# A change to a kernel

A Trainium2 kernel in Tile. Each change is traced through the code before it is run; then its result is given, and at the end why.

## The inputs

From the reference program:

~~~python
kernel_name = 'mk_seq_preln_d2_jaxref_r8_d271b7'
~~~

The reference program's inputs, by name, type and shape:

~~~text
L0_attn_u: float32 [8, 512, 128]
L0_attn_W_in: float32 [128, 128]
L0_attn_W_out: float32 [128, 128]
L0_attn_Wp: float32 [384, 128]
L0_attn_bp: float32 [384]
L0_attn_alpha_log: float32 [128]
L0_attn_delta_bias: float32 [128]
L0_attn_log_gamma: float32 []
L0_ffn_W: float32 [8, 128, 128]
L0_ffn_b: float32 [8, 128]
L0_ffn_logits: float32 [8]
L0_ffn_u: float32 [8]
L1_attn_ln_g: float32 [128]
L1_attn_ln_b: float32 [128]
L1_attn_w_qkvb: float32 [128, 512]
L1_attn_b_qkvb: float32 [512]
L1_attn_w_out: float32 [128, 128]
L1_attn_b_out: float32 [128]
L1_ffn_w_router: float32 [128, 8]
L1_ffn_w1: float32 [8, 128, 512]
L1_ffn_b1: float32 [8, 512]
L1_ffn_w2: float32 [8, 512, 128]
L1_ffn_b2: float32 [8, 128]
~~~

## The kernel

This version passes the check below.

~~~python
from contextlib import ExitStack
import concourse.bass as bass
import concourse.tile as tile
from concourse import mybir
from concourse.masks import make_identity
from concourse._compat import with_exitstack
F32 = mybir.dt.float32
U32 = mybir.dt.uint32
I32 = mybir.dt.int32
AF = mybir.ActivationFunctionType
ALU = mybir.AluOpType
AX = mybir.AxisListType
P = 128
NH = 16
DH = 8
TC = 64
QT = TC // 4
BL = 4
NR = 2 * DH
NE = 8
NHB = 4
SQUARINGS = 24
GROUPS = (2, 2, 2, 1, 1)
TINY = 1e-30
LN_EPS = 1e-5
NORM_EPS = 1e-6
EPS_A = 1e-4
EPS = 1e-12
@with_exitstack
def seq_kernel(
    ctx: ExitStack,
    tc: tile.TileContext,
    u: bass.AP,
    W_in: bass.AP,
    W_out: bass.AP,
    Wp: bass.AP,
    bp: bass.AP,
    alpha_log: bass.AP,
    delta_bias: bass.AP,
    log_gamma: bass.AP,
    ffn_W: bass.AP,
    ffn_b: bass.AP,
    ffn_logits: bass.AP,
    ffn_u: bass.AP,
    ln_g: bass.AP,
    ln_b: bass.AP,
    w_qkvb: bass.AP,
    b_qkvb: bass.AP,
    w_out: bass.AP,
    b_out: bass.AP,
    w_router: bass.AP,
    w1: bass.AP,
    b1: bass.AP,
    w2: bass.AP,
    b2: bass.AP,
    out: bass.AP,
):
    nc = tc.nc
    B, T, D = u.shape
    NT = TC // QT
    NG = T // TC
    N = B * TC
    NB = N // BL
    QN = B * QT
    QB = QT // BL
    CH = [i for i, n in enumerate(GROUPS) for _ in range(n)]
    assert len(CH) == NG
    MAXT = max(GROUPS) * NT
    def blocks_of(n):
        return (2 * n * N - NE) // P + NE
    MAXB = blocks_of(max(GROUPS))
    const = ctx.enter_context(tc.tile_pool(name="const", bufs=1))
    pipe = ctx.enter_context(tc.tile_pool(name="pipe", bufs=1))
    small = ctx.enter_context(tc.tile_pool(name="small", bufs=2))
    scanp = ctx.enter_context(tc.tile_pool(name="scan", bufs=3))
    dram = ctx.enter_context(tc.tile_pool(name="dram", bufs=2, space=bass.MemoryType.DRAM))
    tables = ctx.enter_context(tc.tile_pool(name="tables", bufs=1, space=bass.MemoryType.DRAM))
    ps_mm = ctx.enter_context(tc.tile_pool(name="ps_mm", bufs=2, space=bass.MemoryType.PSUM))
    ps_st = ctx.enter_context(tc.tile_pool(name="ps_st", bufs=1, space=bass.MemoryType.PSUM))
    ps_h = ctx.enter_context(tc.tile_pool(name="ps_h", bufs=2, space=bass.MemoryType.PSUM))
    ps_o = ctx.enter_context(tc.tile_pool(name="ps_o", bufs=2, space=bass.MemoryType.PSUM))
    def ctile(shape, name, dtype=F32):
        return const.tile(shape, dtype, tag=name, name=name)
    def ptile(shape, tag, bufs=1, dtype=F32):
        return pipe.tile(shape, dtype, tag=tag, name=tag, bufs=bufs)
    def stile(shape, tag, dtype=F32):
        return small.tile(shape, dtype, tag=tag, name=tag)
    def gtile(shape, tag, dtype=F32):
        return small.tile(shape, dtype, tag=tag, name=tag, bufs=1)
    def mm_tile():
        return ps_mm.tile([P, N], F32, tag="mm", name="mm")
    def ph_tile():
        return ps_h.tile([P, N], F32, tag="ph", name="ph")
    def po_tile():
        return ps_o.tile([P, N], F32, tag="po", name="po")
    def of_sequence(tile_, g, dram_):
        for b in range(B):
            yield (
                tile_[b * QT : (b + 1) * QT],
                dram_[b, g * TC : (g + 1) * TC, :].rearrange("(q t) d -> t q d", t=QT),
            )
    def load_x(g):
        x = ptile([P, NT, D], "x")
        for dst, src in of_sequence(x, g, u):
            nc.sync.dma_start(dst, src)
        return x
    w_both = ptile([P, 2, P], "hid", 3)
    nc.sync.dma_start(w_both[:, 0, :], W_in)
    nc.sync.dma_start(w_both[:, 1, :], W_out)
    first_x = load_x(0)
    wp_raw = ptile([P, 3, D], "hid", 3)
    nc.sync.dma_start(wp_raw, Wp.rearrange("(c p) d -> p c d", p=P))
    R_BP, R_AL, R_DB, R_G, R_B, R_QKVB, R_B1 = 0, 3, 4, 5, 6, 7, 11
    n_rows = R_B1 + NE * NHB
    rows = ptile([n_rows, P], "hid", 3)
    nc.scalar.dma_start(rows[R_BP : R_BP + 3], bp.rearrange("(c p) -> c p", p=P))
    for r, v in ((R_AL, alpha_log), (R_DB, delta_bias), (R_G, ln_g), (R_B, ln_b)):
        nc.scalar.dma_start(rows[r : r + 1], v.rearrange("(c p) -> c p", p=P))
    nc.scalar.dma_start(rows[R_QKVB : R_QKVB + 4], b_qkvb.rearrange("(c p) -> c p", p=P))
    nc.scalar.dma_start(rows[R_B1:], b1.rearrange("e (c p) -> (e c) p", p=P))
    lg_col = ctile([P, 1], "lg_col")
    nc.scalar.dma_start(lg_col, log_gamma.to_broadcast([P, 1]))
    pick = ctile([P, 2, NE], "pick")
    nc.scalar.dma_start(pick[:, 0, :], ffn_logits.partition_broadcast(P))
    nc.scalar.dma_start(pick[:, 1, :], ffn_u.partition_broadcast(P))
    wqkvb = ctile([P, 4 * P], "wqkvb")
    nc.sync.dma_start(wqkvb, w_qkvb)
    wo = ctile([P, P], "wo")
    nc.sync.dma_start(wo, w_out)
    wr = ctile([P, NE], "wr")
    nc.sync.dma_start(wr, w_router)
    b2_sb = ctile([NE, D], "b2_sb")
    nc.sync.dma_start(b2_sb, b2)
    bout_bc = ctile([P, D], "bout_bc")
    nc.sync.dma_start(bout_bc, b_out.partition_broadcast(P))
    w2_sb = ctile([P, NE, NHB, D], "w2_sb")
    for h in range(2):
        e = slice(h * NE // 2, (h + 1) * NE // 2)
        nc.sync.dma_start(w2_sb[:, e], w2[e].rearrange("e (c p) o -> p e c o", p=P))
    ident = ctile([P, P], "ident")
    make_identity(nc, ident)
    ones = ctile([P, P], "ones")
    nc.vector.memset(ones, 1.0)
    mhalf = ctile([P, NT], "mhalf")
    nc.vector.memset(mhalf, -0.5)
    eps_col = ctile([P, 1], "eps_col")
    nc.vector.memset(eps_col, EPS)
    head_ones = ctile([P, P], "head_ones")
    nc.gpsimd.memset(head_ones, 1.0)
    for base_, step in ((0, 1), (DH - 1, -1)):
        nc.gpsimd.affine_select(
            out=head_ones.rearrange("p (h i) -> p h i", i=DH),
            in_=head_ones.rearrange("p (h i) -> p h i", i=DH),
            pattern=[[-DH * step, NH], [0, DH]],
            compare_op=ALU.is_ge,
            fill=0.0,
            base=base_,
            channel_multiplier=step,
        )
    iota8i = ctile([P, NE], "iota8i", U32)
    nc.gpsimd.iota(iota8i, pattern=[[1, NE]], base=0, channel_multiplier=0)
    iota8 = ctile([P, NE], "iota8")
    nc.vector.tensor_copy(iota8, iota8i)
    before_ones = ctile([P, P], "before_ones")
    nc.gpsimd.memset(before_ones, 1.0)
    nc.gpsimd.affine_select(
        out=before_ones,
        in_=before_ones,
        pattern=[[1, P]],
        compare_op=ALU.is_gt,
        fill=0.0,
        base=0,
        channel_multiplier=-1,
    )
    iotabi = ctile([P, MAXB + 1], "iotabi", U32)
    nc.gpsimd.iota(iotabi, pattern=[[1, MAXB + 1]], base=0, channel_multiplier=0)
    iotab = ctile([P, MAXB + 1], "iotab")
    nc.vector.tensor_copy(iotab, iotabi)
    thresholds = ctile([P, MAXT], "thresholds")
    nc.vector.tensor_scalar_mul(thresholds, iotab[:, 0:MAXT], float(P))
    follows = ctile([P, NE, MAXT], "follows")
    nc.vector.memset(follows, 1.0)
    nc.vector.memset(follows[:, :, 0:1], 0.0)
    iotapi = ctile([P, 1], "iotapi", U32)
    nc.gpsimd.iota(iotapi, pattern=[[0, 1]], base=0, channel_multiplier=1)
    iotap = ctile([P, 1], "iotap")
    nc.vector.tensor_copy(iotap, iotapi)
    st = [ps_st.tile([P, N], F32, tag=f"st{i}", name=f"st{i}") for i in range(2)]
    NS = DH * B * (BL + 1)
    def terms(n):
        return st[n % 2][:, 0:NS].rearrange("p (jb s) -> p jb s", s=BL + 1)
    def w_of(n):
        return st[n % 2][:, NS : NS + B * BL].rearrange("p (b t) -> p b t", t=BL)
    u_16 = st[1][:, NS + B * BL : NS + 5 * B * BL].rearrange("p (b t) -> p b t", b=B)
    nc.vector.memset(st[0], 0.0)
    nc.vector.memset(st[1], 0.0)
    t_mats = []
    for i in range(2):
        t_mats.append(ctile([P, NB, BL * BL], f"tmat{i}"))
        nc.gpsimd.memset(t_mats[i], 0.0)
    so = ctile([P, 26 * QN], "so")
    qk_planes, upds = [], []
    for i in range(2):
        qk_planes.append(ctile([P, BL, N], f"qkp{i}"))
        nc.gpsimd.memset(qk_planes[i], 0.0)
        upds.append(ctile([P, BL + QN], f"upd{i}"))
        nc.vector.memset(upds[i][:, 0:BL], 0.0)
    decay = ctile([P, B, TC + 1], "decay")
    nc.vector.memset(decay[:, :, 0:1], 0.0)
    wT = ctile([P, 5, P], "wT")
    pw = mm_tile()
    for c in range(3):
        nc.tensor.transpose(pw[:, c * P : (c + 1) * P], wp_raw[:, c, :], ident)
    nc.tensor.transpose(pw[:, 3 * P : 4 * P], w_both[:, 0, :], ident)
    nc.vector.tensor_copy(wT[:, 0:4, :], pw.rearrange("p (c k) -> p c k", k=P))
    pr = mm_tile()
    nc.tensor.transpose(pr[:, 0:P], w_both[:, 1, :], ident)
    nc.tensor.transpose(pr[:, P : P + n_rows], rows, ident[:n_rows, :n_rows])
    nc.vector.tensor_copy(wT[:, 4, :], pr[:, 0:P])
    cols = ctile([P, n_rows], "cols")
    nc.vector.tensor_copy(cols, pr[:, P : P + n_rows])
    def col(r):
        return cols[:, r : r + 1]
    FW = NHB * P + NHB
    w1b_dram = tables.tile([NE * P, FW], F32, tag="w1b_dram", name="w1b_dram")
    nc.sync.dma_start(w1b_dram[:, 0 : NHB * P], w1.rearrange("e d f -> (e d) f"))
    nc.sync.dma_start(
        w1b_dram[:, NHB * P :].rearrange("(e p) c -> p e c", p=P),
        cols[:, R_B1:].rearrange("p (e c) -> p e c", c=NHB),
    )
    dbias = ctile([P, 1], "dbias")
    nc.vector.tensor_add(dbias, col(R_BP), col(R_DB))
    nbq = ctile([P, 1], "nbq")
    nc.vector.tensor_scalar_mul(nbq, col(R_QKVB), -1.0)
    def softplus(dst, absx, relux):
        nc.scalar.activation(absx, absx, AF.Exp, scale=-1.0)
        nc.scalar.activation(absx, absx, AF.Ln, bias=1.0)
        nc.gpsimd.tensor_add(dst, absx, relux)
    nalpha = ctile([P, 1], "nalpha")
    sp_a = ctile([P, 2], "sp_a")
    nc.scalar.preload_act_table_set("natural_log_exp_and_others")
    nc.scalar.activation(sp_a[:, 0:1], col(R_AL), AF.Abs)
    nc.vector.tensor_scalar_max(sp_a[:, 1:2], col(R_AL), 0.0)
    softplus(nalpha, sp_a[:, 0:1], sp_a[:, 1:2])
    nc.vector.tensor_scalar_mul(nalpha, nalpha, -1.0)
    pk = ctile([P, 6], "pk")
    sc = ctile([P, NE], "sc")
    ex = ctile([P, NE], "ex")
    nc.vector.tensor_reduce(pk[:, 0:1], pick[:, 0, :], AX.X, ALU.max)
    nc.vector.tensor_scalar_sub(sc, pick[:, 0, :], pk[:, 0:1])
    nc.scalar.activation(ex, sc, AF.Exp)
    nc.vector.tensor_reduce(pk[:, 1:2], ex, AX.X, ALU.add)
    nc.scalar.activation(pk[:, 2:3], pk[:, 1:2], AF.Ln)
    nc.vector.tensor_scalar_sub(sc, sc, pk[:, 2:3])
    nc.scalar.activation(ex, pick[:, 1, :], AF.Ln)
    nc.scalar.activation(ex, ex, AF.Ln, scale=-1.0)
    nc.vector.tensor_sub(sc, sc, ex)
    top = ctile([P, 8], "top")
    topi = ctile([P, 8], "topi", U32)
    nc.vector.max(out=top, in_=sc)
    nc.vector.max_index(out=topi, in_max=top, in_values=sc)
    nc.vector.tensor_copy(pk[:, 3:4], topi[:, 0:1])
    nc.vector.scalar_tensor_tensor(pk[:, 4:5], pk[:, 3:4], float(D), iotap, ALU.mult, ALU.add)
    w_row = ctile([P, 1], "w_row", U32)
    nc.vector.tensor_copy(w_row, pk[:, 4:5])
    b_row = ctile([P, 1], "b_row", U32)
    nc.vector.tensor_copy(b_row, topi[:, 0:1])
    wsel = ctile([P, D], "wsel")
    bsel = ctile([P, D], "bsel")
    for dst, src, row in (
        (wsel, ffn_W.rearrange("e d f -> (e d) f"), w_row),
        (bsel, ffn_b, b_row),
    ):
        nc.gpsimd.indirect_dma_start(
            out=dst[:, :],
            out_offset=None,
            in_=src,
            in_offset=bass.IndirectOffsetOnAxis(ap=row[:, :1], axis=0),
        )
    sp = ctile([P, 24], "sp")
    smax, rmax, tr0, rtr, sums, lam, sig = (sp[:, i : i + 2] for i in (0, 2, 4, 6, 8, 12, 14))
    nc.vector.tensor_reduce(smax, w_both, AX.X, ALU.max, apply_absolute_value=True)
    pm = ph_tile()
    nc.tensor.transpose(pm[0:2, 0:P], smax, ident)
    diag = ctile([2, 4], "diag")
    nc.vector.tensor_reduce(diag[:, 0:1], pm[0:2, 0:P], AX.X, ALU.max)
    nc.vector.tensor_scalar(diag[:, 2:4], ident[0:2, 0:2], diag[:, 0:1], None, ALU.mult)
    pm = ph_tile()
    nc.tensor.matmul(pm[:, 0:2], lhsT=ones[0:2, :], rhs=diag[:, 2:4], start=True, stop=True)
    nc.vector.tensor_scalar_max(smax, pm[:, 0:2], TINY)
    nc.vector.reciprocal(rmax, smax)
    a0 = ptile([P, 2, P], "x3T")
    sq_tmp = ptile([P, 2, P], "yb")
    def over_both(v):
        return v.unsqueeze(2).to_broadcast([P, 2, P])
    def trace_of(dst, src, masks):
        nc.vector.tensor_mul(sq_tmp, src, masks)
        part = stile([P, 2], "part")
        nc.vector.tensor_reduce(part, sq_tmp, AX.X, ALU.add)
        pt = ph_tile()
        nc.tensor.matmul(pt[:, 0:2], lhsT=ones, rhs=part, start=True, stop=True)
        nc.vector.tensor_scalar_max(dst, pt[:, 0:2], TINY)
    def squared(src):
        pq = ph_tile()
        for i in range(2):
            nc.tensor.matmul(
                pq[:, i * P : (i + 1) * P], lhsT=src[:, i, :], rhs=src[:, i, :], start=True, stop=True
            )
        return pq[:, 0 : 2 * P].rearrange("p (i k) -> p i k", k=P)
    eye_both = ident.unsqueeze(1).to_broadcast([P, 2, P])
    cur = ptile([P, 2, P], "xbT", 2)
    nc.vector.tensor_mul(cur, w_both, over_both(rmax))
    for step in range(SQUARINGS + 1):
        sq = squared(cur)
        cur = a0 if step == 0 else ptile([P, 2, P], "xbT", 2)
        if step % 3 == 0:
            nc.vector.tensor_copy(cur, sq)
            trace_of(tr0 if step == 0 else rtr, cur, eye_both)
            nc.vector.reciprocal(rtr, tr0 if step == 0 else rtr)
            nc.vector.tensor_mul(cur, cur, over_both(rtr))
        else:
            nc.vector.tensor_copy(cur, sq)
    trace_of(sums, cur, a0)
    trace_of(rtr, cur, eye_both)
    nc.vector.reciprocal(rtr, rtr)
    nc.vector.tensor_mul(lam, sums, rtr)
    nc.vector.tensor_mul(lam, lam, tr0)
    half = ctile([P, 2], "half")
    nc.vector.memset(half, 0.5)
    nc.gpsimd.tensor_tensor(sig, lam, half, ALU.pow)
    nc.gpsimd.tensor_mul(sig, sig, smax)
    nc.gpsimd.tensor_scalar_max(sig, sig, 1.0)
    gain = ctile([P, 1], "gain")
    nc.gpsimd.tensor_mul(gain, sig[:, 0:1], sig[:, 1:2])
    nc.vector.reciprocal(gain, gain)
    nc.scalar.activation(lg_col, lg_col, AF.Exp)
    nc.gpsimd.tensor_mul(gain, gain, lg_col)
    def statistics(src, part):
        st = stile([P, NT, 6], "st" + part)
        mv = stile([P, NT, 2], "mv" + part)
        for i in range(NT):
            nc.vector.bn_stats(st[:, i, :], src[:, i, :])
            nc.vector.bn_aggr(mv[:, i, :], st[:, i, :])
        rstd = stile([P, NT], "rstd" + part)
        nc.gpsimd.tensor_scalar_add(rstd, mv[:, :, 1], LN_EPS)
        nc.gpsimd.tensor_tensor(rstd, rstd, mhalf, ALU.pow)
        return mv, rstd
    def normalised(src, mv, rstd, part, bufs=1):
        shift = stile([P, NT], "shift" + part)
        nc.vector.scalar_tensor_tensor(shift, mv[:, :, 0], -1.0, rstd, ALU.mult, ALU.mult)
        xn = ptile([P, NT, D], "xn" + part, bufs)
        for i in range(NT):
            nc.scalar.activation(
                xn[:, i, :], src[:, i, :], AF.Identity, bias=shift[:, i : i + 1], scale=rstd[:, i : i + 1]
            )
        return xn
    def transposed(xn, psum=mm_tile):
        pt = psum()
        for i in range(NT):
            nc.tensor.transpose(pt[:, i * P : (i + 1) * P], xn[:, i, :], ident)
        return pt
    def project(weights, xT):
        pt = mm_tile()
        nc.tensor.matmul(pt, lhsT=weights, rhs=xT, start=True, stop=True)
        return pt
    def tokens_out(xT, weights, psum=mm_tile):
        pt = psum()
        for i in range(NT):
            nc.tensor.matmul(
                pt[:, i * P : (i + 1) * P], lhsT=xT[:, i * P : (i + 1) * P], rhs=weights, start=True, stop=True
            )
        return pt.rearrange("p (i d) -> p i d", d=D)
    def over_tiles(v):
        return v.unsqueeze(1).to_broadcast([P, NT, D])
    z_prev = None
    def ssm(x):
        nonlocal z_prev
        mv, rstd = statistics(x, "a")
        xT = ptile([P, N], "xT")
        nc.scalar.copy(xT, transposed(normalised(x, mv, rstd, "a")))
        pd = project(wT[:, 0, :], xT)
        t1 = ptile([P, N], "a1")
        t2 = ptile([P, N], "a2")
        nc.vector.tensor_scalar(t2, pd, dbias, 0.0, ALU.add, ALU.max)
        nc.scalar.preload_act_table_set("natural_log_exp_and_others")
        nc.scalar.activation(t1, pd, AF.Abs, bias=dbias)
        softplus(t1, t1, t2)
        nc.scalar.activation(t1, t1, AF.Exp, scale=nalpha)
        nc.vector.tensor_scalar_min(t1, t1, 1.0 - EPS_A)
        tb = ptile([P, N], "a3")
        nc.scalar.activation(tb, project(wT[:, 1, :], xT), AF.Tanh, bias=col(R_BP + 1))
        tcc = ptile([P, N], "a4")
        nc.scalar.activation(tcc, project(wT[:, 2, :], xT), AF.Tanh, bias=col(R_BP + 2))
        a2 = ptile([P, N], "a5")
        nc.scalar.activation(a2, t1, AF.Square)
        r = ptile([P, N], "a6")
        nc.scalar.activation(r, tb, AF.Square)
        p = ptile([P, N], "a7")
        nc.scalar.activation(p, tcc, AF.Square)
        nc.gpsimd.tensor_add(p, p, a2)
        nc.gpsimd.tensor_mul(a2, a2, r)
        d = t2
        nc.vector.tensor_sub(d, p, r)
        nc.vector.tensor_mul(d, d, d)
        nc.vector.scalar_tensor_tensor(d, a2, 4.0, d, ALU.mult, ALU.add)
        nc.scalar.activation(d, d, AF.Ln, bias=eps_col)
        nc.scalar.activation(d, d, AF.Exp, scale=0.5)
        nc.gpsimd.tensor_add(p, p, r)
        nc.vector.tensor_add(p, p, d)
        nc.vector.tensor_scalar(p, p, 0.5, EPS, ALU.mult, ALU.add)
        nc.vector.tensor_scalar_max(p, p, 1.0)
        nc.scalar.activation(p, p, AF.Ln)
        nc.scalar.activation(p, p, AF.Exp, scale=-0.5)
        def by_quarter(v):
            return v.rearrange("p (q b t) -> p q b t", b=B, t=QT)
        def steps_of(v):
            return v.rearrange("p b (q t) -> p q b t", t=QT)
        nc.vector.tensor_mul(steps_of(decay[:, :, 1:]), by_quarter(t1), by_quarter(p))
        nc.gpsimd.tensor_mul(tb, tb, p)
        nc.gpsimd.tensor_mul(tcc, tcc, p)
        drive = ptile([P, B, TC + 1], "drive")
        pu = project(wT[:, 3, :], xT)
        nc.vector.tensor_mul(steps_of(drive[:, :, 1:]), by_quarter(tb), by_quarter(pu))
        z = ptile([P, B, TC + 1], "z")
        if z_prev is None:
            nc.vector.memset(drive[:, :, 0:1], 0.0)
        else:
            nc.vector.tensor_copy(drive[:, :, 0:1], z_prev[:, :, TC : TC + 1])
        nc.vector.tensor_tensor_scan(
            z.rearrange("p b t -> p (b t)"),
            decay.rearrange("p b t -> p (b t)"),
            drive.rearrange("p b t -> p (b t)"),
            0.0,
            ALU.mult,
            ALU.add,
        )
        z_prev = z
        nc.gpsimd.tensor_mul(by_quarter(r), by_quarter(tcc), steps_of(z[:, :, 0:TC]))
        x1 = ptile([P, NT, D], "x1")
        nc.vector.scalar_tensor_tensor(x1, tokens_out(r, wT[:, 4, :]), gain, x, ALU.mult, ALU.add)
        return x1
    def linear(x1):
        mv, rstd = statistics(x1, "a")
        xT = ptile([P, N], "xT")
        nc.vector.tensor_copy(xT, transposed(normalised(x1, mv, rstd, "a")))
        x1b = ptile([P, NT, D], "a3")
        nc.gpsimd.tensor_add(x1b, x1, over_tiles(bsel))
        x2 = ptile([P, NT, D], "x2", 2)
        nc.vector.tensor_add(x2, tokens_out(xT, wsel), x1b)
        return x2
    def by_block(v):
        return v.rearrange("p (k t) -> p k t", t=BL)
    def delta_in(g, x2):
        mv, rstd = statistics(x2, "b")
        rstd2 = stile([P, NT], "rstd2")
        nc.gpsimd.tensor_mul(rstd2, rstd, rstd)
        nc.gpsimd.tensor_mul(rstd2, rstd2, mv[:, :, 1])
        nc.gpsimd.tensor_scalar_add(rstd2, rstd2, LN_EPS)
        nc.gpsimd.tensor_tensor(rstd2, rstd2, mhalf, ALU.pow)
        xin = normalised(x2, mv, rstd, "b")
        xh = ptile([P, NT, D], "xh")
        for i in range(NT):
            nc.scalar.mul(xh[:, i, :], xin[:, i, :], rstd2[:, i : i + 1])
        base = ptile([P, NT, D], "base", 2)
        nc.gpsimd.tensor_add(base, x2, xin)
        nc.gpsimd.tensor_add(base, base, over_tiles(bout_bc))
        nT = ptile([P, N], "b1")
        nc.scalar.activation(nT, transposed(xh), AF.Identity, bias=col(R_B), scale=col(R_G))
        kn = ptile([P, N], "kn")
        n2 = ptile([P, N], "b2")
        pk_ = project(wqkvb[:, P : 2 * P], nT)
        nc.scalar.activation(kn, pk_, AF.Identity, bias=col(R_QKVB + 1))
        nc.scalar.activation(n2, pk_, AF.Square, bias=col(R_QKVB + 1))
        pn = project(head_ones, n2)
        nc.vector.tensor_scalar_max(n2, pn, NORM_EPS * NORM_EPS)
        nc.scalar.activation(n2, n2, AF.Ln)
        nc.scalar.activation(n2, n2, AF.Exp, scale=-0.5)
        nc.gpsimd.tensor_mul(kn, kn, n2)
        qn = ptile([P, N], "qn")
        nc.scalar.activation(qn, project(wqkvb[:, 0:P], nT), AF.Identity, bias=nbq, scale=-1.0)
        beta = ptile([P, N], "beta")
        nc.scalar.activation(beta, project(wqkvb[:, 3 * P : 4 * P], nT), AF.Sigmoid, bias=col(R_QKVB + 3))
        vals = ptile([P, N], "vals")
        nc.scalar.activation(
            vals, project(wqkvb[:, 2 * P : 3 * P], nT), AF.Identity, bias=col(R_QKVB + 2)
        )
        scratch = dram.tile([2, NT, P, QN], F32, tag="scratch", name="scratch")
        for x, src in enumerate((qn, kn)):
            nc.sync.dma_start(
                scratch[x].rearrange("q p c -> p q c"), src.rearrange("p (q c) -> p q c", c=QN)
            )
        kb, qb, bb = by_block(kn), by_block(qn), by_block(beta)
        pa, pb, pc, pd = (ptile([P, N], t) for t in ("b3", "b4", "b2", "b5"))
        nc.gpsimd.tensor_mul(pa, qn, kn)
        pb, pc, pd = by_block(pb), by_block(pc), by_block(pd)
        nc.gpsimd.tensor_mul(pd[:, :, 0:3], kb[:, :, 1:4], kb[:, :, 0:3])
        nc.gpsimd.tensor_mul(pd[:, :, 3:4], kb[:, :, 3:4], kb[:, :, 0:1])
        nc.gpsimd.tensor_mul(pc[:, :, 2:4], kb[:, :, 2:4], kb[:, :, 0:2])
        nc.gpsimd.tensor_mul(pc[:, :, 0:2], qb[:, :, 2:4], kb[:, :, 0:2])
        nc.gpsimd.tensor_mul(pb[:, :, 0:3], qb[:, :, 1:4], kb[:, :, 0:3])
        nc.gpsimd.tensor_mul(pb[:, :, 3:4], qb[:, :, 3:4], kb[:, :, 0:1])
        tm = t_mats[g % 2]
        planes = qk_planes[g % 2]
        flat = lambda v: v.rearrange("p k t -> p (k t)")
        a1 = ptile([P, NB, 4], "b6")
        an = ptile([P, NB, 4], "b1")
        a2, n2_ = an[:, :, 0:2], an[:, :, 2:4]
        ps = by_block(project(head_ones, flat(pd)))
        nc.scalar.copy(a1, ps)
        ps = by_block(project(head_ones, flat(pc)))
        nc.scalar.copy(a2, ps[:, :, 2:4])
        nc.scalar.copy(by_block(planes[:, 1, :])[:, :, 2:4], ps[:, :, 0:2])
        nc.scalar.mul(tm[:, :, 0 : BL * BL : BL + 1], bb, -1.0)
        nc.gpsimd.tensor_mul(a1[:, :, 0:3], a1[:, :, 0:3], bb[:, :, 1:4])
        nc.gpsimd.tensor_mul(a1[:, :, 3:4], a1[:, :, 3:4], bb[:, :, 3:4])
        nc.gpsimd.tensor_mul(a2, a2, bb[:, :, 2:4])
        nc.gpsimd.tensor_mul(tm[:, :, 4:15:5], a1[:, :, 0:3], bb[:, :, 0:3])
        nc.gpsimd.tensor_mul(n2_, a1[:, :, 1:3], a1[:, :, 0:2])
        nc.gpsimd.tensor_sub(n2_, a2, n2_)
        nc.gpsimd.tensor_mul(tm[:, :, 8:14:5], n2_, bb[:, :, 0:2])
        nc.gpsimd.tensor_mul(a2[:, :, 1:2], a2[:, :, 1:2], a1[:, :, 0:1])
        nc.gpsimd.tensor_mul(n2_[:, :, 0:1], n2_[:, :, 0:1], a1[:, :, 2:3])
        nc.gpsimd.tensor_sub(a1[:, :, 3:4], a1[:, :, 3:4], a2[:, :, 1:2])
        nc.gpsimd.tensor_sub(a1[:, :, 3:4], a1[:, :, 3:4], n2_[:, :, 0:1])
        nc.gpsimd.tensor_mul(tm[:, :, 12:13], a1[:, :, 3:4], bb[:, :, 0:1])
        nc.scalar.copy(planes[:, 3, :], project(head_ones, pa))
        ps = by_block(project(head_ones, flat(pb)))
        nc.scalar.copy(by_block(planes[:, 2, :])[:, :, 1:4], ps[:, :, 0:3])
        nc.scalar.copy(by_block(planes[:, 0, :])[:, :, 3:4], ps[:, :, 3:4])
        return scratch, vals, base
    n_block = 0
    def delta_rule(g, scratch, vals, base):
        nonlocal n_block
        tm = t_mats[g % 2].rearrange("p (q b k) s -> p q b k s", q=NT, b=B)
        x3 = ptile([P, NT, D], "x3", 2)
        for q in range(NT):
            cols_q = slice(q * QN, (q + 1) * QN)
            kq = scanp.tile([P, NR * QN], F32, tag="kq", name="kq")
            odd = q % 2
            xq, xk = odd, 1 - odd
            q0, w0, v0 = ((0, 9, 17), (18, 8, 8))[odd]
            for x, src in ((xq, scratch[0, q]), (xk, scratch[1, q])):
                spread = bass.AP(src.tensor, src.offset, [[DH * QN, NH], [0, DH], [1, DH * QN]])
                nc.sync.dma_start(kq[:, x * DH * QN : (x + 1) * DH * QN], spread)
            nc.sync.dma_start(so[:, v0 * QN : (v0 + 1) * QN], vals[:, cols_q])
            kq_v = kq.rearrange("p (x jb t) -> p x jb t", x=2, t=QT)
            kq_k = kq_v[:, xk].rearrange("p (j b) t -> p j b t", b=B)
            so_0 = so[:, 9 * odd * QN : 9 * odd * QN + 1]
            so_v = bass.AP(
                so_0.tensor,
                so_0.offset,
                [list(so_0.ap[0]), [9 * QN, 2], [QT, DH * B], [1, QT]],
            )
            so_r = so[:, w0 * QN : (w0 + 9) * QN].rearrange("p (r b t) -> p b t r", b=B, t=QT)
            for k in range(QB):
                n = n_block
                n_block += 1
                ts = slice(k * BL, (k + 1) * BL)
                sum_n, w = terms(n), w_of(n)
                u4 = u_16[:, :, ts]
                state = sum_n[:, :, BL].unsqueeze(1).unsqueeze(3).to_broadcast([P, 2, DH * B, BL])
                nc.vector.tensor_mul(so_v[:, :, :, ts], kq_v[:, :, :, ts], state)
                nc.vector.tensor_reduce(w, so_r[:, :, ts, :], AX.X, ALU.add)
                prod = scanp.tile([P, B, BL, BL], F32, tag="prod", name="prod", bufs=1)
                nc.vector.tensor_mul(
                    prod,
                    tm[:, q, :, k, :].rearrange("p b (t s) -> p b t s", s=BL),
                    w.unsqueeze(2).to_broadcast([P, B, BL, BL]),
                )
                nc.vector.tensor_reduce(u4, prod, AX.X, ALU.add)
                nc.vector.tensor_mul(
                    sum_n[:, :, 0:BL].rearrange("p (j b) t -> p j b t", b=B),
                    kq_k[:, :, :, ts],
                    u4.unsqueeze(1).to_broadcast([P, DH, B, BL]),
                )
                nc.vector.tensor_reduce(terms(n + 1)[:, :, BL], sum_n, AX.X, ALU.add)
            with tc.high_priority():
                upd = upds[odd]
                nc.scalar.copy(upd[:, BL:].rearrange("p (b t) -> p b t", b=B), u_16)
                mine = qk_planes[g % 2][:, :, cols_q]
                before_ = upd[:, 1:2]
                shifted = bass.AP(
                    before_.tensor, before_.offset, [list(before_.ap[0]), [1, BL], [1, QN]]
                )
                nc.gpsimd.tensor_mul(mine, mine, shifted)
                pt = po_tile()[:, 0:D]
                for j in range(DH):
                    nc.tensor.matmul(
                        pt, lhsT=so[:, (q0 + j) * QN : (q0 + j + 1) * QN], rhs=wo, start=(j == 0), stop=False
                    )
                for d in range(BL):
                    nc.tensor.matmul(pt, lhsT=mine[:, d, :], rhs=wo, start=False, stop=(d == BL - 1))
                nc.vector.tensor_add(x3[:, q, :], pt, base[:, q, :])
        return x3
    def route(g, x3, group):
        mv, rstd = statistics(x3, "e")
        x3n = normalised(x3, mv, rstd, "e", 2)
        x3T = ptile([P, N], "x3T")
        nc.vector.tensor_copy(x3T, transposed(x3n, po_tile))
        pl = po_tile()
        for i in range(NT):
            nc.tensor.matmul(
                pl[:, i * NE : (i + 1) * NE], lhsT=x3T[:, i * P : (i + 1) * P], rhs=wr, start=True, stop=True
            )
        pl = pl[:, 0 : NT * NE].rearrange("p (i e) -> p i e", e=NE)
        def over_experts(v):
            return v.unsqueeze(2).to_broadcast([P, NT, NE])
        stat = stile([P, NT], "stat")
        prob = stile([P, NT, NE], "prob")
        nc.vector.tensor_reduce(stat, pl, AX.X, ALU.max)
        nc.vector.tensor_sub(prob, pl, over_experts(stat))
        nc.scalar.activation(prob, prob, AF.Exp)
        nc.vector.tensor_reduce(stat, prob, AX.X, ALU.add)
        nc.vector.reciprocal(stat, stat)
        nc.vector.tensor_mul(prob, prob, over_experts(stat))
        best = small.tile([P, NT, 8], F32, tag="best", name="best", bufs=4)
        besti = stile([P, NT, 8], "besti", U32)
        bestf = stile([P, NT, 8], "bestf")
        for i in range(NT):
            nc.vector.max(out=best[:, i, :], in_=prob[:, i, :])
            nc.vector.max_index(out=besti[:, i, :], in_max=best[:, i, :], in_values=prob[:, i, :])
        nc.vector.tensor_copy(bestf, besti)
        both = stile([P, NT, NE], "both")
        tiles = slice(len(group["chunks"]) * NT, (len(group["chunks"]) + 1) * NT)
        for c in range(2):
            nc.vector.tensor_tensor(
                group["chosen"][:, c, tiles, :],
                iota8.unsqueeze(1).to_broadcast([P, NT, NE]),
                over_experts(bestf[:, :, c]),
                ALU.is_equal,
            )
        nc.vector.tensor_add(
            group["taken"][:, :, tiles].rearrange("p e i -> p i e"),
            group["chosen"][:, 0, tiles, :],
            group["chosen"][:, 1, tiles, :],
        )
        nc.vector.tensor_mul(
            both, prob, group["taken"][:, :, tiles].rearrange("p e i -> p i e")
        )
        pt = po_tile()
        for i in range(NT):
            nc.tensor.transpose(pt[0:NE, i * P : (i + 1) * P], both[:, i, :], ident)
        probT = ptile([NE, N], "x3T")
        nc.scalar.copy(probT, pt[0:NE, :])
        acc = ptile([P, NT, D], "acc", 3)
        nc.vector.tensor_add(acc, tokens_out(probT, b2_sb, po_tile), x3)
        group["chunks"].append((g, x3n, best, acc))
    n_done = []
    places = [
        tables.tile([MAXB * P, D], F32, tag=f"places{i}", name=f"places{i}") for i in range(2)
    ]
    zeros = ptile([P, D], "yb")
    nc.vector.memset(zeros, 0.0)
    for table in places:
        nc.sync.dma_start(
            table.rearrange("(j p) d -> p j d", p=P), zeros.unsqueeze(1).to_broadcast([P, MAXB, D])
        )
    def new_group(n):
        nt = n * NT
        return {
            "n": n,
            "chunks": [],
            "chosen": stile([P, 2, MAXT, NE], "chosen")[:, :, 0:nt, :],
            "taken": stile([P, NE * MAXT], "taken")[:, 0 : NE * nt].rearrange("p (e i) -> p e i", e=NE),
        }
    def experts(group):
        n = group["n"]
        nt, nblk = n * NT, blocks_of(n)
        chosen, taken = group["chosen"], group["taken"].rearrange("p e i -> p (e i)")
        pr = po_tile()
        earlier, totals = pr[:, 0 : NE * nt], pr[:, NE * nt : 2 * NE * nt]
        nc.tensor.matmul(totals, lhsT=ones, rhs=taken, start=True, stop=True)
        nc.tensor.matmul(earlier, lhsT=before_ones, rhs=taken, start=True, stop=True)
        if nt == MAXT:
            mask = follows.rearrange("p e i -> p (e i)")
        else:
            mask = gtile([P, NE * nt], "mask")
            nc.vector.tensor_copy(mask.rearrange("p (e i) -> p e i", e=NE), follows[:, :, 0:nt])
        runf = gtile([P, NE * MAXT], "runf")[:, 0 : NE * nt]
        nc.vector.tensor_tensor_scan(runf, mask, totals, 0.0, ALU.mult, ALU.add)
        run = runf.rearrange("p (e i) -> p e i", e=NE)
        full = gtile([P, NE, MAXT], "full")[:, :, 0:nt]
        nc.vector.tensor_tensor(
            full,
            run[:, :, nt - 1 : nt].to_broadcast([P, NE, nt]),
            thresholds[:, 0:nt].unsqueeze(1).to_broadcast([P, NE, nt]),
            ALU.is_gt,
        )
        nblks = gtile([P, NE], "nblks")
        nc.vector.tensor_reduce(nblks, full, AX.X, ALU.add)
        ends = gtile([P, NE], "ends")
        nc.vector.tensor_tensor_scan(ends, ones[:, 0:NE], nblks, 0.0, ALU.mult, ALU.add)
        place = gtile([P, NE * MAXT], "place")[:, 0 : NE * nt]
        nc.vector.tensor_sub(place, runf, totals)
        nc.vector.tensor_add(place, place, earlier)
        starts = gtile([P, NE], "starts")
        nc.vector.tensor_sub(starts, ends, nblks)
        place = place.rearrange("p (e i) -> p e i", e=NE)
        nc.vector.scalar_tensor_tensor(
            place, starts.unsqueeze(2).to_broadcast([P, NE, nt]), float(P), place, ALU.mult, ALU.add
        )
        nc.vector.tensor_mul(
            chosen, chosen, place.rearrange("p e i -> p i e").unsqueeze(1).to_broadcast([P, 2, nt, NE])
        )
        destf = gtile([P, 2, MAXT], "destf")[:, :, 0:nt]
        nc.vector.tensor_reduce(destf, chosen, AX.X, ALU.add)
        dest = stile([P, 2, MAXT], "dest", U32)
        nc.vector.tensor_copy(dest[:, :, 0:nt], destf)
        of_block = gtile([1, MAXB, NE], "of_block")[:, 0:nblk]
        nc.vector.tensor_tensor(
            of_block,
            ends[0:1].unsqueeze(1).to_broadcast([1, nblk, NE]),
            iotab[0:1, 0:nblk].unsqueeze(2).to_broadcast([1, nblk, NE]),
            ALU.is_le,
        )
        expert = gtile([1, MAXB], "expert")[:, 0:nblk]
        nc.vector.tensor_reduce(expert, of_block, AX.X, ALU.add)
        where = stile([1, 2, MAXB], "where", I32)[:, :, 0:nblk]
        for i, size in enumerate((NHB * P, P)):
            nc.vector.tensor_scalar(where[:, i], expert, NE - 1.0, float(size), ALU.min, ALU.mult)
        table = places[len(n_done) % 2]
        n_done.append(n)
        results = dram.tile([MAXB * P, D], F32, tag="results", name="results")
        for k, (_, x3n, _, _) in enumerate(group["chunks"]):
            for c in range(2):
                for i in range(NT):
                    nc.gpsimd.indirect_dma_start(
                        out=table[0 : nblk * P, :],
                        out_offset=bass.IndirectOffsetOnAxis(
                            ap=dest[:, c, k * NT + i : k * NT + i + 1], axis=0
                        ),
                        in_=x3n[:, i, :],
                        in_offset=None,
                    )
        def of_blocks(engine, values, size):
            return nc.values_load_multi_w_load_instructions(
                values,
                engines=[engine],
                min_val=0,
                max_val=(NE - 1) * size,
                skip_runtime_bounds_check_because="an expert's number is at most NE - 1 by ALU.min",
            )[1]
        w2_f = w2_sb.rearrange("p e c o -> p (e c o)")
        quads = {}
        def hidden_of(j):
            j0, i = j - j % 4, j % 4
            m = min(4, nblk - j0)
            if i == 0:
                xb = ptile([P, 4, D], "xb", 2)[:, 0:m]
                nc.sync.dma_start(xb, table[j0 * P : (j0 + m) * P].rearrange("(j p) d -> p j d", p=P))
                pt = po_tile()
                for k in range(m):
                    nc.tensor.transpose(pt[:, k * P : (k + 1) * P], xb[:, k, :], ident)
                xbT = ptile([P, N], "xbT", 2)[:, 0 : m * P]
                nc.vector.tensor_copy(xbT, pt[:, 0 : m * P])
                ats = of_blocks(mybir.EngineType.PE, where[:, 0, j0 : j0 + m], NHB * P)
                row_ats = of_blocks(mybir.EngineType.SP, where[:, 1, j0 : j0 + m], P)
                quads[j0] = xbT, ats, row_ats
            xbT, ats, row_ats = quads[j0]
            w1b = ptile([P, FW], "w1b", 4)
            nc.sync.dma_start(w1b, w1b_dram[bass.ds(row_ats[i], P), :])
            ph = ph_tile()
            hid = ptile([P, N], "hid", 3)
            for c in range(NHB):
                cs = slice(c * P, (c + 1) * P)
                nc.tensor.matmul(
                    ph[:, cs], lhsT=w1b[:, cs], rhs=xbT[:, i * P : (i + 1) * P], start=True, stop=True
                )
            for c in range(NHB):
                cs = slice(c * P, (c + 1) * P)
                nc.scalar.activation(
                    hid[:, cs], ph[:, cs], AF.Gelu_apprx_tanh, bias=w1b[:, NHB * P + c : NHB * P + c + 1]
                )
            return hid
        following = hidden_of(0)
        po = None
        for j in range(nblk):
            hid = following
            if j + 1 < nblk:
                following = hidden_of(j + 1)
            j0, i = j - j % 4, j % 4
            m = min(4, nblk - j0)
            if i == 0:
                po = po_tile()
            at = quads[j0][1][i]
            for c in range(NHB):
                nc.tensor.matmul(
                    po[:, i * P : (i + 1) * P],
                    lhsT=hid[:, c * P : (c + 1) * P],
                    rhs=w2_f[:, bass.ds(at + c * P, P)],
                    start=(c == 0),
                    stop=(c == NHB - 1),
                )
            if i == m - 1:
                yb = ptile([P, 4, D], "yb")[:, 0:m]
                nc.vector.tensor_copy(yb, po[:, 0 : m * P].rearrange("p (j d) -> p j d", d=D))
                nc.sync.dma_start(results[j0 * P : (j0 + m) * P].rearrange("(j p) d -> p j d", p=P), yb)
        for k, (g, _, best, acc) in enumerate(group["chunks"]):
            for c in range(2):
                back = ptile([P, NT, D], "back")
                for i in range(NT):
                    nc.gpsimd.indirect_dma_start(
                        out=back[:, i, :],
                        out_offset=None,
                        in_=results[0 : nblk * P, :],
                        in_offset=bass.IndirectOffsetOnAxis(
                            ap=dest[:, c, k * NT + i : k * NT + i + 1], axis=0
                        ),
                    )
                for i in range(NT):
                    nc.vector.scalar_tensor_tensor(
                        acc[:, i, :], back[:, i, :], best[:, i, c : c + 1], acc[:, i, :], ALU.mult, ALU.add
                    )
            for src, dst in of_sequence(acc, g, out):
                nc.sync.dma_start(dst, src)
    group = new_group(GROUPS[0])
    def after(g, x3):
        nonlocal group
        route(g, x3, group)
        if len(group["chunks"]) == group["n"]:
            experts(group)
            if g + 1 < NG:
                group = new_group(GROUPS[CH[g + 1]])
    def first_layers(g):
        return linear(ssm(first_x if g == 0 else load_x(g)))
    x2s = {0: first_layers(0)}
    ready = delta_in(0, x2s.pop(0))
    x2s[1] = first_layers(1)
    x3 = None
    for g in range(NG):
        now = ready
        if g + 1 < NG:
            ready = delta_in(g + 1, x2s.pop(g + 1))
        if g + 2 < NG:
            x2s[g + 2] = first_layers(g + 2)
        if g > 0:
            after(g - 1, x3)
        x3 = delta_rule(g, *now)
    after(NG - 1, x3)
_INS = [
    "L0_attn_u",
    "L0_attn_W_in",
    "L0_attn_W_out",
    "L0_attn_Wp",
    "L0_attn_bp",
    "L0_attn_alpha_log",
    "L0_attn_delta_bias",
    "L0_attn_log_gamma",
    "L0_ffn_W",
    "L0_ffn_b",
    "L0_ffn_logits",
    "L0_ffn_u",
    "L1_attn_ln_g",
    "L1_attn_ln_b",
    "L1_attn_w_qkvb",
    "L1_attn_b_qkvb",
    "L1_attn_w_out",
    "L1_attn_b_out",
    "L1_ffn_w_router",
    "L1_ffn_w1",
    "L1_ffn_b1",
    "L1_ffn_w2",
    "L1_ffn_b2",
]
_OUTS = [((8, 512, 128), "float32")]
def kernel(**inputs):
    import numpy as _np
    import concourse.bacc as _bacc
    import concourse.tile as _tile
    from concourse import mybir as _mybir
    from concourse.bass_utils import run_bass_kernel_spmd as _run
    nc = _bacc.Bacc("TRN2", target_bir_lowering=False, num_devices=1)
    arrays, args = {}, []
    for name in _INS:
        a = _np.asarray(inputs[name])
        a = _np.ascontiguousarray(a.reshape(1, 1) if a.ndim == 0 else a)
        arrays[f"in_{name}_dram"] = a
        args.append(nc.dram_tensor(f"in_{name}_dram", a.shape, _mybir.dt.from_np(a.dtype), kind="ExternalInput").ap())
    for i, (shape, dtype) in enumerate(_OUTS):
        dt = _mybir.dt.from_np(_np.dtype(dtype))
        args.append(nc.dram_tensor(f"out_{i}_dram", shape, dt, kind="ExternalOutput").ap())
    with _tile.TileContext(nc) as tc:
        seq_kernel(tc, *args)
    r = _run(nc, [arrays], core_ids=[0])
    got = tuple(r.results[0][f"out_{i}_dram"] for i in range(len(_OUTS)))
    return got[0]
~~~

## The check

Each version is built for the chip and then run in the instruction-level simulator with its race detector on. The run must end, and the outputs must be finite and agree with the reference within bounds. A version can fail by a data race, a semaphore race, a deadlock, NaN or inf, wrong values, a read of memory that it has not written, or a refusal by the build. The simulator fills memory that was never written with NaN and refuses most reads of bytes that still belong to an earlier tile. Tile gives a tile its slot at its first write; tiles of one tag take their slots in the order in which the code first writes them, while other ready work may be reordered; a deadlock over slots is found when the kernel is built.

## Change 1, to the kernel above

~~~diff
--- before.py
+++ after.py
@@ -1,4 +1,5 @@
-from contextlib import ExitStack
+from collections import deque
+from contextlib import ExitStack, contextmanager
 import concourse.bass as bass
 import concourse.tile as tile
 from concourse import mybir
@@ -75,6 +76,7 @@
     scanp = ctx.enter_context(tc.tile_pool(name="scan", bufs=3))
     dram = ctx.enter_context(tc.tile_pool(name="dram", bufs=2, space=bass.MemoryType.DRAM))
     tables = ctx.enter_context(tc.tile_pool(name="tables", bufs=1, space=bass.MemoryType.DRAM))
+    kept_p = ctx.enter_context(tc.tile_pool(name="kept_p", bufs=6, space=bass.MemoryType.DRAM))
     ps_mm = ctx.enter_context(tc.tile_pool(name="ps_mm", bufs=2, space=bass.MemoryType.PSUM))
     ps_st = ctx.enter_context(tc.tile_pool(name="ps_st", bufs=1, space=bass.MemoryType.PSUM))
     ps_h = ctx.enter_context(tc.tile_pool(name="ps_h", bufs=2, space=bass.MemoryType.PSUM))
@@ -529,6 +531,25 @@
         nc.scalar.copy(by_block(planes[:, 0, :])[:, :, 3:4], ps[:, :, 3:4])
         return scratch, vals, base
     n_block = 0
+    later = deque()
+    @contextmanager
+    def behind(ins):
+        traced = nc.cur_bb.bb.instructions
+        last = traced[-1]
+        yield
+        start = next(k for k in reversed(range(len(traced))) if traced[k] is last) + 1
+        for i in traced[start:]:
+            tc.add_manual_dep(
+                i,
+                ins.name,
+                mybir.DependencyInfo(mybir.DependencyClass.NoSync, mybir.DependencyReason.DATA),
+                reason="behind",
+            )
+    def quarter_done(ins):
+        with behind(ins):
+            for _ in range(1 + (len(later) > 6)):
+                if later:
+                    later.popleft()()
     def delta_rule(g, scratch, vals, base):
         nonlocal n_block
         tm = t_mats[g % 2].rearrange("p (q b k) s -> p q b k s", q=NT, b=B)
@@ -573,7 +594,7 @@
                     kq_k[:, :, :, ts],
                     u4.unsqueeze(1).to_broadcast([P, DH, B, BL]),
                 )
-                nc.vector.tensor_reduce(terms(n + 1)[:, :, BL], sum_n, AX.X, ALU.add)
+                last = nc.vector.tensor_reduce(terms(n + 1)[:, :, BL], sum_n, AX.X, ALU.add)
             with tc.high_priority():
                 upd = upds[odd]
                 nc.scalar.copy(upd[:, BL:].rearrange("p (b t) -> p b t", b=B), u_16)
@@ -591,6 +612,7 @@
                 for d in range(BL):
                     nc.tensor.matmul(pt, lhsT=mine[:, d, :], rhs=wo, start=False, stop=(d == BL - 1))
                 nc.vector.tensor_add(x3[:, q, :], pt, base[:, q, :])
+            quarter_done(last.ins)
         return x3
     def route(g, x3, group):
         mv, rstd = statistics(x3, "e")
@@ -613,7 +635,7 @@
         nc.vector.tensor_reduce(stat, prob, AX.X, ALU.add)
         nc.vector.reciprocal(stat, stat)
         nc.vector.tensor_mul(prob, prob, over_experts(stat))
-        best = small.tile([P, NT, 8], F32, tag="best", name="best", bufs=4)
+        best = small.tile([P, NT, 8], F32, tag="best", name="best", bufs=6)
         besti = stile([P, NT, 8], "besti", U32)
         bestf = stile([P, NT, 8], "bestf")
         for i in range(NT):
@@ -642,9 +664,11 @@
             nc.tensor.transpose(pt[0:NE, i * P : (i + 1) * P], both[:, i, :], ident)
         probT = ptile([NE, N], "x3T")
         nc.scalar.copy(probT, pt[0:NE, :])
-        acc = ptile([P, NT, D], "acc", 3)
+        acc = ptile([P, NT, D], "acc")
         nc.vector.tensor_add(acc, tokens_out(probT, b2_sb, po_tile), x3)
-        group["chunks"].append((g, x3n, best, acc))
+        kept = kept_p.tile([NT, P, D], F32, tag="kept", name="kept")
+        nc.sync.dma_start(kept.rearrange("q p d -> p q d"), acc)
+        group["chunks"].append((g, x3n, best, kept))
     n_done = []
     places = [
         tables.tile([MAXB * P, D], F32, tag=f"places{i}", name=f"places{i}") for i in range(2)
@@ -659,6 +683,7 @@
         nt = n * NT
         return {
             "n": n,
+            "n_routed": 0,
             "chunks": [],
             "chosen": stile([P, 2, MAXT, NE], "chosen")[:, :, 0:nt, :],
             "taken": stile([P, NE * MAXT], "taken")[:, 0 : NE * nt].rearrange("p (e i) -> p e i", e=NE),
@@ -721,17 +746,19 @@
         table = places[len(n_done) % 2]
         n_done.append(n)
         results = dram.tile([MAXB * P, D], F32, tag="results", name="results")
-        for k, (_, x3n, _, _) in enumerate(group["chunks"]):
-            for c in range(2):
-                for i in range(NT):
-                    nc.gpsimd.indirect_dma_start(
-                        out=table[0 : nblk * P, :],
-                        out_offset=bass.IndirectOffsetOnAxis(
-                            ap=dest[:, c, k * NT + i : k * NT + i + 1], axis=0
-                        ),
-                        in_=x3n[:, i, :],
-                        in_offset=None,
-                    )
+        def scatter():
+            for k, (_, x3n, _, _) in enumerate(group["chunks"]):
+                for c in range(2):
+                    for i in range(NT):
+                        nc.gpsimd.indirect_dma_start(
+                            out=table[0 : nblk * P, :],
+                            out_offset=bass.IndirectOffsetOnAxis(
+                                ap=dest[:, c, k * NT + i : k * NT + i + 1], axis=0
+                            ),
+                            in_=x3n[:, i, :],
+                            in_offset=None,
+                        )
+        later.append(scatter)
         def of_blocks(engine, values, size):
             return nc.values_load_multi_w_load_instructions(
                 values,
@@ -772,53 +799,69 @@
                     hid[:, cs], ph[:, cs], AF.Gelu_apprx_tanh, bias=w1b[:, NHB * P + c : NHB * P + c + 1]
                 )
             return hid
-        following = hidden_of(0)
-        po = None
-        for j in range(nblk):
-            hid = following
-            if j + 1 < nblk:
-                following = hidden_of(j + 1)
-            j0, i = j - j % 4, j % 4
+        hids = {}
+        def four(j0):
             m = min(4, nblk - j0)
-            if i == 0:
-                po = po_tile()
-            at = quads[j0][1][i]
-            for c in range(NHB):
-                nc.tensor.matmul(
-                    po[:, i * P : (i + 1) * P],
-                    lhsT=hid[:, c * P : (c + 1) * P],
-                    rhs=w2_f[:, bass.ds(at + c * P, P)],
-                    start=(c == 0),
-                    stop=(c == NHB - 1),
-                )
-            if i == m - 1:
-                yb = ptile([P, 4, D], "yb")[:, 0:m]
-                nc.vector.tensor_copy(yb, po[:, 0 : m * P].rearrange("p (j d) -> p j d", d=D))
-                nc.sync.dma_start(results[j0 * P : (j0 + m) * P].rearrange("(j p) d -> p j d", p=P), yb)
-        for k, (g, _, best, acc) in enumerate(group["chunks"]):
+            if j0 == 0:
+                hids[0] = hidden_of(0)
+            po = po_tile()
+            for i in range(m):
+                j = j0 + i
+                if j + 1 < nblk:
+                    hids[j + 1] = hidden_of(j + 1)
+                hid, at = hids.pop(j), quads[j0][1][i]
+                for c in range(NHB):
+                    nc.tensor.matmul(
+                        po[:, i * P : (i + 1) * P],
+                        lhsT=hid[:, c * P : (c + 1) * P],
+                        rhs=w2_f[:, bass.ds(at + c * P, P)],
+                        start=(c == 0),
+                        stop=(c == NHB - 1),
+                    )
+            yb = ptile([P, 4, D], "yb")[:, 0:m]
+            nc.vector.tensor_copy(yb, po[:, 0 : m * P].rearrange("p (j d) -> p j d", d=D))
+            nc.sync.dma_start(results[j0 * P : (j0 + m) * P].rearrange("(j p) d -> p j d", p=P), yb)
+        for j0 in range(0, nblk, 4):
+            later.append(lambda j0=j0: four(j0))
+        backs = {}
+        def fetch(k):
+            kept = group["chunks"][k][3]
+            acc = ptile([P, NT, D], "fin")
+            nc.sync.dma_start(acc, kept.rearrange("q p d -> p q d"))
+            back = [ptile([P, NT, D], f"back{c}") for c in range(2)]
             for c in range(2):
-                back = ptile([P, NT, D], "back")
                 for i in range(NT):
                     nc.gpsimd.indirect_dma_start(
-                        out=back[:, i, :],
+                        out=back[c][:, i, :],
                         out_offset=None,
                         in_=results[0 : nblk * P, :],
                         in_offset=bass.IndirectOffsetOnAxis(
                             ap=dest[:, c, k * NT + i : k * NT + i + 1], axis=0
                         ),
                     )
+            backs[k] = acc, back
+        def finish(k):
+            g, _, best, _ = group["chunks"][k]
+            acc, back = backs[k]
+            for c in range(2):
                 for i in range(NT):
                     nc.vector.scalar_tensor_tensor(
-                        acc[:, i, :], back[:, i, :], best[:, i, c : c + 1], acc[:, i, :], ALU.mult, ALU.add
+                        acc[:, i, :], back[c][:, i, :], best[:, i, c : c + 1], acc[:, i, :], ALU.mult, ALU.add
                     )
             for src, dst in of_sequence(acc, g, out):
                 nc.sync.dma_start(dst, src)
+        for k in range(n):
+            later.append(lambda k=k: fetch(k))
+            later.append(lambda k=k: finish(k))
     group = new_group(GROUPS[0])
     def after(g, x3):
         nonlocal group
-        route(g, x3, group)
-        if len(group["chunks"]) == group["n"]:
-            experts(group)
+        mine = group
+        later.append(lambda: route(g, x3, mine))
+        mine["n_routed"] += 1
+        if mine["n_routed"] == mine["n"]:
+            filled = group
+            later.append(lambda: experts(filled))
             if g + 1 < NG:
                 group = new_group(GROUPS[CH[g + 1]])
     def first_layers(g):
@@ -837,6 +880,8 @@
             after(g - 1, x3)
         x3 = delta_rule(g, *now)
     after(NG - 1, x3)
+    while later:
+        later.popleft()()
 _INS = [
     "L0_attn_u",
     "L0_attn_W_in",
~~~

### Trace

1. The diff in order.
- Imports `deque` and `contextmanager`.
- A DRAM pool `kept_p` with 6 bufs.
- `later`, `behind` and `quarter_done`. `quarter_done` pops one queued piece, or two if `len(later) > 6`, and adds NoSync edges from that piece's instructions to a given instruction.
- `last` names the closing `tensor_reduce` of each quarter, and `quarter_done(last.ins)` follows each quarter's high-priority tail.
- `best` goes from 4 to 6 bufs.
- `acc` goes from 3 bufs to 1 and is stored to a `kept` DRAM tile.
- `n_routed` is added to the group.
- The scatter is wrapped as a piece. The block loop is cut into `four(j0)`.
- The tail becomes `fetch(k)` and `finish(k)`, with tags `fin`, `back0` and `back1`.
- `after` queues `route` and `experts` instead of calling them. A final loop drains the queue.

2. Space. `acc` loses two tiles of 4*128*4 = 2048 bytes per partition. `fin` and `back0`/`back1` in place of `back` add two. `best` adds 2*4*8*4 = 256 bytes. Growth is small; no sum is made here.

3. Does a closure see a changed value? In `after`, `g` and `x3` are parameters of that call, and `mine` and `filled` are locals. `j0=j0` and `k=k` bind early. `group` inside `experts` is its own parameter. Each piece keeps the right tiles.

4. `kept`: `nc.sync.dma_start(kept.rearrange("q p d -> p q d"), acc)` writes all NT*P*D elements. `fetch` reads them under the same tile with the mirrored view. Eight DRAM tiles are made, and at most a few chunks are open at once. Tile's tracking orders the DRAM write before the read. This access closes.

5. `four(j0)`: with N = 8*64 = 512, a group of 2 has nblk = (2048-8)//128 + 8 = 15 + 8 = 23, so j0 = 0, 4, ..., 20, six pieces. At j0 = 0, `hids[0]` is made first, then `po`. At i = 3, `hidden_of(4)` takes a second `po` slot for its transposes while the first is open. Two slots suffice, and that second tile is released by the copy to `xbT`. At j0 = 20, m = 3 and the last trip makes no `hidden_of(23)`. Every `hids.pop(j)` finds its entry. Accumulation groups in the bank run one after another, each with its own start. This closes.

6. Queue by hand. R = route, E = experts, S = scatter, F = four, f/fin = fetch/finish.
- g=0: empty.
- g=1: `after(0)` gives [R0]; q0 runs R0, and q1 to q3 run nothing.
- g=2: `after(1)` gives [R1, E0]. q0 runs R1. q1 runs E0, which adds S, six F, f0, fin0, f1, fin1, making 11. q2 (11 > 6) runs S and F0. q3 (9) runs F4 and F8. 7 remain.
- g=3: `after(2)` appends R2, making 8. q0 runs F12 and F16, leaving 6. q1 (6 is not above 6) runs F20. q2 runs f0. q3 runs fin0. Left: [f1, fin1, R2].
- g=4: `after(3)` appends R3 and E1, making 5. q0 runs f1, q1 fin1, q2 R2, q3 R3.
So the route of chunk 2 is traced after quarter 2 of `delta_rule(4)`.

7. Which tiles must live that long? `x3 = ptile([P, NT, D], "x3", 2)` has two slots. Chunks 0 and 1 take both. Chunk 2 needs chunk 0's release: R0 was traced in g=1, earlier than the first write in g=2. Chunk 3 needs chunk 1: R1 was traced in g=2. Chunk 4 needs chunk 2's slot at its first write, `nc.vector.tensor_add(x3[:, q, :], pt, base[:, q, :])` at q = 0 of `delta_rule(4)`. Chunk 2 is read by R2, in `statistics`, in `normalised`, and last in `nc.vector.tensor_add(acc, tokens_out(probT, b2_sb, po_tile), x3)`. A release depends on all accessors, so the first write in q0 waits for R2, which stands after q2.

8. Can R2 be hoisted ahead so that the wait ends? `behind(last.ins)` ties every instruction of R2 to the last `tensor_reduce` of q2. That reduce may itself run: the scan depends on `kq` (3 slots), `so`, `u_16` and `st`, not on `x3`. R2's statistics can therefore start, using the `small` tags. The question moves to what R2 needs next.

9. R2 needs PSUM through `transposed(x3n, po_tile)`. Tag `po` has 2 slots. In `delta_rule(4)`, q0's `pt` is released only by its add into chunk 4's x3, which is blocked by step 7. q1's `pt` is held the same way, by an add into that unplaced tile. Neither f1 nor fin1 takes a `po` tile. q2's `pt` is next in code order for the tag and finds no slot, and R2's first `po` tile stands behind it. Even without that order, both slots are occupied.

10. The cycle: q0's add waits for the release of x3 of chunk 2; that waits for R2's add into `acc`; that waits for R2's `po` tiles; those wait for the `pt` of q0 and q1, which wait for their adds into chunk 4's x3. High priority on the tail changes the choice among ready work only, and nothing here is ready. No other release frees a `po` slot: the pieces F0 to F20 of the first group have copied out theirs already.

11. Other places. `xne` has two slots. The scatter of group 0 is traced in g=2, before R2 writes a third `x3n`. `chosen` and `taken` of group 2 are first written only in R4, after E0. The `places` and `results` tables keep their dependencies under Tile's tracking, so no race shows there. `zeros` is written into tag `yb` and stored before any piece runs.

12. Weighing: the counts in step 6 are Python-time integers, so the cycle exists on every schedule. Slot allocation would meet it while the kernel is built, before any value or race can be examined. The forecast is a deadlock over the `x3` and `po` slots in `delta_rule(4)`.

Verdict before the run: it deadlocks (chance of passing: 4 in 100).

### Result

The version deadlocked.

~~~text
DeadlockException: Deadlock detected!
Tile x3_3611 (needed by I-3659, InstTensorTensor from kernel.py::614) is waiting for a slot of tag 'x3' (without tag= or offset=, a tile's tag is its name) of pool 'pipe' (bufs=2); all of that tag's slots are held by x3_2007, x3_2911.
Tile po_3786 (needed by I-3787, InstMatmult from kernel.py::609) is waiting for a slot of tag 'po' (without tag= or offset=, a tile's tag is its name) of pool 'ps_o' (bufs=2); all of that tag's slots are held by po_3646, po_3722.
Tile kq_4755 (needed by I-4756, InstDMACopy from kernel.py::565) is waiting for a slot of tag 'kq' (without tag= or offset=, a tile's tag is its name) of pool 'scan' (bufs=3); all of that tag's slots are held by kq_4231, kq_4309, kq_4478.
Tile base_4024 (needed by I-4025, InstTensorTensor from kernel.py::467) is waiting for a slot of tag 'base' (without tag= or offset=, a tile's tag is its name) of pool 'pipe' (bufs=2); all of that tag's slots are held by base_2705, base_3403.
Tile vals_4054 (needed by I-4057, InstActivation from kernel.py::486) is waiting for a slot of tag 'vals' (without tag= or offset=, a tile's tag is its name) of pool 'pipe' (bufs=1); all of that tag's slots are held by vals_3433.
Tile mm_4094 (needed by I-4095, InstMatmult from kernel.py::366) is waiting for a slot of tag 'mm' (without tag= or offset=, a tile's tag is its name) of pool 'ps_mm' (bufs=2); all of that tag's slots are held by mm_4055, mm_4077.
If the tiles on a line above must be live at the same time, raise bufs= for their tag or give some of them another tag.
  line 927, in kernel: with _tile.TileContext(nc) as tc:
~~~

## Trying a fix

Steps 7 and 10 found it: x3_3611 is chunk 4's tile, x3_2007 and x3_2911 are chunks 2 and 3, po_3646 and po_3722 the pt of q0 and q1. Queued routes need three x3 slots; sharing acc's tag with fin pays for the third.

~~~diff
--- before.py
+++ after.py
@@ -554,5 +554,5 @@
         nonlocal n_block
         tm = t_mats[g % 2].rearrange("p (q b k) s -> p q b k s", q=NT, b=B)
-        x3 = ptile([P, NT, D], "x3", 2)
+        x3 = ptile([P, NT, D], "x3", 3)
         for q in range(NT):
             cols_q = slice(q * QN, (q + 1) * QN)
@@ -827,5 +827,5 @@
         def fetch(k):
             kept = group["chunks"][k][3]
-            acc = ptile([P, NT, D], "fin")
+            acc = ptile([P, NT, D], "acc")
             nc.sync.dma_start(acc, kept.rearrange("q p d -> p q d"))
             back = [ptile([P, NT, D], f"back{c}") for c in range(2)]
~~~

Chunk 4 now waits for R1, chunk 5 for R2 and chunk 7 for R4, all traced earlier. The recounted SBUF sum stays near 211,136 of about 212,800 bytes; a third x3 alone would exceed it. fetch and finish stay adjacent, so acc needs one slot. The risk is xne: R4 and R6 wait for scatters traced after them, but those scatters take no new tile and do not depend on those routes. Chance of passing: 82 in 100.

The patched version passed the check.

The pass bears out the cause and shows that the two lines suffice together; the patched version was not run on a chip. It cures the fault. It gives up one slot's overlap: a `fetch` now waits for the route's `acc` to be stored, and a route waits for `finish`. That a third `x3` alone would exceed SBUF is a hand sum no run tested. The queue's order is another place to mend.

## Why change 1 failed

Tiles of one tag are placed in code order, and a slot is freed only after the last use of its tile. The last read must therefore be reachable without the work that waits for the slot. The rule comes from the stated checks on slots. The passing kernel called `route(g, x3, group)` from `after`, so each route was traced before the next `delta_rule`, and two `x3` slots were enough.

On a chip. The build stops while the instructions are being ordered, so no program exists and nothing reaches a chip.

The trace in hindsight. The forecast was right, with the right cause. Steps 6, 7, 9 and 10 decided it, and they hold: recounted, 23 blocks, six pieces, 11 queued entries, and 8, 6, 5, 4, 3, then 5 all stand.

Step 4's "at most a few chunks are open at once" was not counted, and the failing version did not run, so neither that nor the race doubts of step 11 were tested there. The patched version keeps those lines and passed.

To carry over. When work that last reads a tile is moved into a shared queue, run the queue by hand and see whether this read is traced before the tag's slots are needed again. Where it is traced later, as the scatters are that R4 and R6 wait for in the patched version, check that neither the read nor anything it depends on needs the waiting work or a slot, such as PSUM, that this work holds.
